# A change to a kernel

A Trainium2 kernel in raw Bass. Each change is traced through the code before it is run; then its result is given, and at the end why.

## The inputs

The reference program's inputs, by name, type and shape:

~~~text
x: float32 [3125, 64]
src: int32 [103125]
dst: int32 [103125]
edge_attr_3: float32 [103125, 3]
L0_gnn_W: float32 [64, 64]
L0_gnn_c: float32 [1]
L1_gnn_W: float32 [64]
L1_gnn_a: float32 [128]
L2_gnn_Wd1: float32 [3, 64]
L2_gnn_bd1: float32 [64]
L2_gnn_g1: float32 [64]
L2_gnn_b1: float32 [64]
L2_gnn_Wd2: float32 [64, 64]
L2_gnn_bd2: float32 [64]
L2_gnn_g2: float32 [64]
L2_gnn_b2: float32 [64]
L2_gnn_W1: float32 [64, 64]
L2_gnn_W2: float32 [64, 64]
L2_gnn_W3: float32 [64, 64]
L3_gnn_W1_l: float32 [64, 128]
L3_gnn_W1_r: float32 [64, 128]
L3_gnn_b1: float32 [128]
L3_gnn_W3_l: float32 [128, 64]
L3_gnn_W3_r: float32 [128, 64]
L3_gnn_b3: float32 [64]
~~~

## The kernel

This version passes the check below. Parts that the changes do not touch are left out, as marked.

~~~python
from contextlib import ExitStack
import concourse.bass as bass
import numpy as np
from concourse import mybir
P = 128
N = 3125
E = 103125
F = 64
NBK = -(-N // P)
NP = NBK * P
PADN = NP - 1
CT = 4
# ... lines 13 to 18 left out
SPANS = [(k * BANK, min(BANK, NP - k * BANK)) for k in range(-(-NP // BANK))]
# ... lines 20 to 38 left out
    def sem(name, pool_dma=False):
        if pool_dma:
            return nc.alloc_semaphore(name)
        used.append(ctx.enter_context(nc.semaphore(name)))
        return used[-1]
# ... lines 44 to 63 left out
        then = Count(dve, step)
# ... lines 65 to 92 left out
GW = 4
# ... lines 94 to 96 left out
def edge_tables(nc, d, k):
    with ExitStack() as ctx:
        sb, ps, sem = tools(nc, ctx)
# ... lines 100 to 108 left out
        cnt = sb("cnt", [P, 4], F32)
# ... lines 110 to 127 left out
        prod = sb("wd1_prod", [F, 10])
        gram = sb("wd1_gram", [P, 10])
        tps = ctx.enter_context(nc.psum_tensor("tps", [P, 2, 4, BANK], F32))
        loaded = sem("ends_loaded")
# ... lines 132 to 353 left out
        _, _, sem = tools(nc, ctx)
# ... lines 355 to 397 left out
W65 = F + 1
# ... lines 399 to 401 left out
        self.eng, self.sem, self.n, self.at = eng, sem, 0, {}
# ... lines 403 to 410 left out
def over_blocks(eng, body):
    with eng.Fori(0, NBK // 2) as h:
        body(h, 0)
        body(h, 1)
    body(NBK // 2, 0)
# ... lines 416 to 427 left out
def norm_sq(nc, then, out, v, sq, name=None):
    then(nc.vector.tensor_tensor(sq[:, :, :], v, v, ALU.mult))
    then(nc.vector.tensor_reduce(out, sq[:, :, :], AX.X, ALU.add), name)
def limit_norm(nc, then, v, nrm, t, lim, c2=None):
# ... lines 432 to 445 left out
    then(nc.vector.scalar_tensor_tensor(out=out, in0=out, scalar=0.5, in1=small, op0=ALU.mult, op1=ALU.subtract))
# ... lines 447 to 456 left out
def hyperbolic_nodes(nc, d, k):
    with ExitStack() as ctx:
        sb, ps, sem = tools(nc, ctx)
# ... lines 460 to 467 left out
        pt = ps("n_pt", [P, 7, BANK])
        loaded, dsem, asem = sem("l0_loaded"), sem("l0_dve"), sem("l0_act")
        turned, evac, prod, aug_turned, aug_evac = (sem(f"l0_{x}") for x in
# ... lines 471 to 474 left out
        with nc.Block() as block:
# ... lines 476 to 482 left out
            def _(dve):
# ... lines 484 to 523 left out
                for g in range(4):
                    dve.wait_ge(prod, g + 1)
                    lo, hi = 8 * g, min(NBK, 8 * g + 8)
# ... lines 527 to 559 left out
            def _(act):
# ... lines 561 to 564 left out
                def logs(name):
                    act.wait_ge(dsem, at_[name])
                    nc.scalar.activation(lnp, y, ACT.Ln, bias=1.0)
                    nc.scalar.activation(lnm, y, ACT.Ln, scale=-1.0, bias=1.0).then_inc(asem, 1)
# ... lines 569 to 574 left out
                for i, (a, w) in enumerate(SPANS):
                    act.wait_ge(turned, i + 1)
                    nc.scalar.copy(vt[:, a:a + w], pt[0:F, i, 0:w]).then_inc(evac, 1)
                root("t_sq")
                act.wait_ge(dsem, at_["tn"])
                nc.scalar.activation(th, pn, ACT.Tanh, scale=rc).then_inc(asem, 1)
                root("nu", nu)
                for i, (a, w) in enumerate(SPANS):
                    act.wait_ge(aug_turned, i + 1)
                    nc.scalar.copy(k["hT"][0:W66, 0, a:a + w], pt[0:W66, i, 0:w]).then_inc(aug_evac, 1)
                logs("y2")
                for i, (a, w) in enumerate(SPANS):
                    act.wait_ge(aug_turned, NS + i + 1)
                    nc.scalar.copy(k["hT"][0:W66, 1, a:a + w], pt[0:W66, i, 0:w]).then_inc(aug_evac, 1)
            @block.tensor
            def _(pe):
# ... lines 591 to 599 left out
                for g in range(4):
# ... lines 601 to 604 left out
                    last.then_inc(prod, 1)
# ... lines 606 to 612 left out
PARTS = ((0, 3), (3, len(SPANS)))
def columns(part):
    lo, hi = PARTS[part]
    return slice(SPANS[lo][0], SPANS[hi - 1][0] + SPANS[hi - 1][1])
def pair_distances(nc, d, k):
    with ExitStack() as ctx:
        sb, ps, sem = tools(nc, ctx)
# ... lines 620 to 625 left out
        top = sb("pd_top", [P, NP])
# ... lines 627 to 636 left out
        root, added, logs = ([sem(f"pd_{x}{c}") for c in range(2)] for x in ("root", "added", "logs"))
        lhs_ready, loaded, stored, fixed, penned, leasted = (
            [sem(f"pd_{x}{s}") for s in range(2)]
            for x in ("lhs_ready", "loaded", "stored", "fixed", "penned", "leasted"))
        prods, clipped, raised, lowered, topped = (
            sem(f"pd_{x}") for x in ("prods", "clipped", "raised", "lowered", "topped"))
# ... lines 643 to 646 left out
        with nc.Block() as block:
            @block.sync
            def _(sp):
                def load(h, s):
                    sp.wait_ge(penned[s], h)
                    sp.dma_start(half[:, s, :], d["halves"][bass.ds((2 * h + s) * P, P), :]).then_inc(loaded[s], 16)
                def store(h, s):
                    sp.wait_ge(fixed[s], h + 1)
                    sp.dma_start(d["near"][bass.ds((2 * h + s) * P, P), :], out[:, s, :]).then_inc(stored[s], 16)
# ... lines 656 to 676 left out
            def _(pe):
# ... lines 678 to 693 left out
                pe.wait_ge(topped, NBK)
# ... lines 695 to 706 left out
            def _(act):
                def roots(h, s):
                    n = 2 * h + s
                    for c in range(2):
                        cs = columns(c)
                        act.wait_ge(clipped, NS * n + PARTS[c][1])
                        nc.scalar.activation(root1[:, s, cs], m[:, s, cs], ACT.Sqrt, bias=1.0).then_inc(root[c], 1)
                        act.wait_ge(root[c], 2 * n + 1)
                        nc.scalar.sqrt(m[:, s, cs], m[:, s, cs]).then_inc(root[c], 1)
                def logarithms(h, s):
                    n = 2 * h + s
                    act.wait_ge(stored[s], 16 * h)
                    for c in range(2):
                        cs = columns(c)
                        act.wait_ge(added[c], n + 1)
                        nc.scalar.activation(out[:, s, cs], m[:, s, cs], ACT.Ln).then_inc(logs[c], 1)
# ... lines 723 to 730 left out
                nc.scalar.activation(topc[:, 1, :], topc[:, 0, :], ACT.Sqrt, bias=1.0).then_inc(top_rooted, 1)
# ... lines 732 to 735 left out
                for b in range(NBK):
                    act.wait_ge(row, b + 1)
                    nc.scalar.copy(k["toprow"][:, b * P:(b + 1) * P], dn[:, b % 2, 0:P]).then_inc(row_out, 1)
            @block.vector
            def _(dve):
# ... lines 741 to 749 left out
                def joined(h, s, c):
                    cs = columns(c)
                    dve.wait_ge(root[c], 2 * (2 * h + s) + 2)
                    V.tensor_tensor(m[:, s, cs], m[:, s, cs], root1[:, s, cs], ALU.add).then_inc(added[c], 1)
# ... lines 754 to 770 left out
                def lower(h, s):
                    n = 2 * h + s
                    dve.wait_ge(topped, n)
                    for i, (a, w) in enumerate(SPANS):
                        dve.wait_ge(raised, NS * n + i + 1)
                        V.tensor_tensor(top[:, a:a + w], top[:, a:a + w], dn[:, i, 0:w], ALU.min).then_inc(lowered, 1)
# ... lines 777 to 779 left out
                    V.tensor_tensor(top[:, here], top[:, here], own_least[:, s, :], ALU.min).then_inc(topped, 1)
# ... lines 781 to 786 left out
                V.memset(top[:, :], BIG).then_inc(top_far, 1)
# ... lines 788 to 831 left out
def near_sums(nc, d, k):
    with ExitStack() as ctx:
        sb, ps, sem = tools(nc, ctx)
        near = sb("ns_near", [P, 2, NP])
        cnt = sb("ns_cnt", [P, 2, NP])
        z = sb("ns_z", [P, 2, NP])
        w_ = sb("ns_w", [P, 2, NP])
        val = sb("ns_val", [P, 2, W65])
        acc = ps("ns_acc", [P, 7, BANK])
        near_loaded, cnt_loaded, zed, exped, val_ready, summed = (
            [sem(f"ns_{x}{s}") for s in range(2)]
            for x in ("near_loaded", "cnt_loaded", "zed", "exped", "val_ready", "summed"))
        weighed = [[sem(f"ns_weighed{s}_{c}") for c in range(2)] for s in range(2)]
        done = sem("ns_done")
        with nc.Block() as block:
            @block.sync
            def _(sp):
                def load(h, s):
                    rows = bass.ds((2 * h + s) * P, P)
                    sp.wait_ge(zed[s], 2 * h)
                    sp.dma_start(near[:, s, :], d["near"][rows, :]).then_inc(near_loaded[s], 16)
                    for c in range(2):
                        sp.wait_ge(weighed[s][c], h)
                    sp.dma_start(cnt[:, s, :], d["counts"][rows, :]).then_inc(cnt_loaded[s], 16)
                over_blocks(sp, load)
            @block.gpsimd
            def _(pool):
                def body(h, s):
                    pool.wait_ge(summed[s], 2 * h)
                    nc.gpsimd.tensor_copy(val[:, s, :].unsqueeze(1), k["val"][:, bass.ds(2 * h + s, 1), 0:W65])\
                      .then_inc(val_ready[s], 1)
                over_blocks(pool, body)
            @block.vector
            def _(dve):
                def less_top(h, s, c):
                    cs = columns(c)
                    dve.wait_ge(near_loaded[s], 16 * h + 16)
                    dve.wait_ge(weighed[s][c], h)
                    nc.vector.tensor_tensor(z[:, s, cs], near[:, s, cs], k["toprow"][:, cs],
                                            ALU.subtract).then_inc(zed[s], 1)
                def weigh(h, s, c):
                    cs = columns(c)
                    dve.wait_ge(cnt_loaded[s], 16 * h + 16)
                    dve.wait_ge(exped[s], 2 * h + c + 1)
                    dve.wait_ge(summed[s], 2 * h)
                    nc.vector.scalar_tensor_tensor(out=w_[:, s, cs], in0=z[:, s, cs], scalar=3e38, in1=cnt[:, s, cs],
                                                   op0=ALU.min, op1=ALU.mult).then_inc(weighed[s][c], 1)
                for c in range(2):
                    less_top(0, 0, c)
                with dve.Fori(0, NBK // 2) as h:
                    for s in range(2):
                        for c in range(2):
                            less_top(h + s, 1 - s, c)
                            weigh(h, s, c)
                for c in range(2):
                    weigh(NBK // 2, 0, c)
            @block.scalar
            def _(act):
                def body(h, s):
                    for c in range(2):
                        cs = columns(c)
                        act.wait_ge(zed[s], 2 * h + c + 1)
                        nc.scalar.activation(z[:, s, cs], z[:, s, cs], ACT.Exp, scale=k["cc"][:, 4:5]).then_inc(exped[s], 1)
                over_blocks(act, body)
                act.wait_ge(done, 1)
                for i, (a, w) in enumerate(SPANS):
                    nc.scalar.copy(k["sums"][0:W65, a:a + w], acc[0:W65, i, 0:w])
            @block.tensor
            def _(pe):
                zero_sums(nc, k, acc, W65)
# ... lines 902 to 910 stand in the diff
            last = nc.tensor.matmul(acc[0:W65, i, 0:w], val[:, s, :], w_[:, s, a:a + w],
                                    start=False, stop=False, skip_group_check=True)
        last.then_inc(summed[s], 1)
def elu(nc, then, act_exp, v, t):
    then(nc.vector.tensor_scalar(t, v, 0.0, None, ALU.min), "elu")
    act_exp()
    then(nc.vector.tensor_scalar(v, v, 0.0, -1.0, ALU.max, ALU.add))
    then(nc.vector.tensor_tensor(v, v, t, ALU.add))
def end_hyperbolic(nc, d, k):
    with ExitStack() as ctx:
        sb, ps, sem = tools(nc, ctx)
        v = sb("eh_v", [P, NBK, F])
        t = sb("eh_t", [P, NBK, F])
# ... lines 924 to 930 left out
        with nc.Block() as block:
            @block.tensor
            def _(pe):
                back_blocks(pe, nc, k, pb, k["sums"], W65, back)
            @block.vector
            def _(dve):
# ... lines 937 to 943 left out
                for g in range(4):
                    lo, hi = 7 * g, min(NBK, 7 * g + 7)
                    rows = pb[:, g, 0:(hi - lo) * W65].rearrange("p (b f) -> p b f", f=W65)
                    then(nc.vector.tensor_scalar(den[:, lo:hi], rows[:, :, F], 1e-16, None, ALU.add))
                    then(nc.vector.reciprocal(den[:, lo:hi], den[:, lo:hi]))
                    then(nc.vector.tensor_tensor(v[:, lo:hi, :], rows[:, :, 0:F],
                                                 den[:, lo:hi].unsqueeze(2).to_broadcast([P, hi - lo, F]), ALU.mult))
# ... lines 951 to 970 left out
            def _(act):
                at_ = steps["dve"]
                act.wait_ge(dsem, at_["elu"])
                nc.scalar.activation(t[:, :, :], t[:, :, :], ACT.Exp).then_inc(asem, 1)
# ... lines 975 to 977 left out
                nc.scalar.activation(th, zn, ACT.Tanh, scale=rc).then_inc(asem, 1)
                act.wait_ge(dsem, at_["var"])
                nc.scalar.sqrt(nr, t2).then_inc(asem, 1)
def take_edges(nc, d, k):
    with ExitStack() as ctx:
        sb, ps, sem = tools(nc, ctx)
# ... lines 984 to 988 left out
        copied, loaded, compared, reduced, summed, kept = (
            sem(f"te_{x}") for x in ("copied", "loaded", "compared", "reduced", "summed", "kept"))
        with nc.Block() as block:
# ... lines 992 to 1004 left out
            def _(dve):
# ... lines 1006 to 1009 left out
                dve.wait_ge(summed, 1)
                nc.vector.tensor_copy(k["unsorted"][:, :], fp[:, 0:1]).then_inc(kept, 1)
            @block.tensor
            def _(pe):
                pe.wait_ge(reduced, 1)
                nc.tensor.matmul(fp[:, 0:1], fall[:, :], k["ones"][:, 0:1], start=True, stop=True).then_inc(summed, 1)
def sort_edges(nc, d, k):
    with ExitStack() as ctx:
        sb, ps, sem = tools(nc, ctx)
# ... lines 1019 to 1028 left out
        before = sb("so_before", [P, P], F16)
        rest = sb("so_rest", [P, P], F16)
        all_ = sb("so_all", [P, P], F16)
        val = sb("so_val", [P, 5])
        vali = sb("so_vali", [P, 2], I32)
        pl = sb("so_pl", [P, 5], I32)
        acc = ps("so_acc", [P, 7, BANK])
        loaded, made, masks_ready, step, shifted = (
            sem(f"so_{x}") for x in ("loaded", "made", "masks_ready", "step", "shifted"))
# ... lines 1038 to 1042 left out
        with nc.Block() as block:
# ... lines 1044 to 1059 left out
                    def add(w, start):
                        for i, (a, n) in enumerate(SPANS):
                            last = nc.tensor.matmul(acc[:, i, 0:n], w, hot[:, a:a + n], start=start, stop=False,
                                                    skip_group_check=True)
                        return last
# ... lines 1065 to 1080 left out
            def _(pool):
                falls = pool.value_load(k["unsorted"][0:1, 0:1], min_val=0, max_val=EP)
                with pool.If(falls > 0):
# ... lines 1084 to 1093 left out
                    with pool.Fori(0, NT) as t:
                        pool.wait_ge(shifted, t + 1)
                        pool.sem_inc(opened, 1)
# ... lines 1097 to 1102 left out
            def _(dve):
                falls = dve.value_load(k["unsorted"][0:1, 0:1], min_val=0, max_val=EP)
                with dve.If(falls > 0):
# ... lines 1106 to 1110 left out
                    with dve.Fori(0, NT) as t:
                        dve.wait_ge(used, t)
                        TS(hot[:, :], k["iota16"][:, :], dsh[:, bass.ds(t, 1)], None, ALU.is_equal).then_inc(hots, 1)
# ... lines 1114 to 1119 left out
                    with dve.Fori(0, NT) as t:
                        dve.wait_ge(used, t + NT)
                        TS(hot[:, :], k["iota16"][:, :], dsh[:, bass.ds(t, 1)], None, ALU.is_equal).then_inc(hots, 1)
# ... lines 1123 to 1127 left out
                        V.tensor_reduce(place[:, bass.ds(t, 1)], tmp[:, :], AX.X, ALU.add).then_inc(step, 1)
# ... lines 1129 to 1149 left out
def counts(nc, d, k):
    with ExitStack() as ctx:
        sb, ps, sem = tools(nc, ctx)
# ... lines 1153 to 1161 left out
        acc = ps("acc", [P, 2 * GW, BANK])
# ... lines 1163 to 1171 left out
        with nc.Block() as block:
            @block.vector
            def _(dve):
# ... lines 1175 to 1182 left out
                with dve.Fori(0, NBATCH // RING) as h:
                    for s in range(RING):
# ... lines 1185 to 1189 left out
                        for i in range(BATCH):
                            TS(src_hot[:, s, i, 0:PART].unsqueeze(1), k["iota16"][:, 0:PART].unsqueeze(1),
                               k["col_key"][:, bass.ds(BATCH * b + i, 1)], None, ALU.is_equal).then_inc(hot, 1)
# ... lines 1193 to 1232 left out
            def _(act):
                act.wait_ge(nil_made, 2)
                with act.Fori(0, NGRP // 2) as h:
                    for s in range(2):
# ... lines 1237 to 1239 left out
                        act.sem_inc(passed, 1)
                        for i in range(GW):
                            bank = GW * s + i
                            ready = act.value_load(k["drops"][0:1, bass.ds(GW * g + i, 1)], min_val=RING + 1, max_val=NBATCH + RING)
                            act.wait_ge(used, ready)
                            act.sem_inc(passed, 1)
                            nc.scalar.copy(cbuf[:, s, i, 0:PART + 1], acc[:, bank, 0:PART + 1]).then_inc(drained[s], 1)
                            act.wait_ge(drained[s], GW * h + i + 1)
                            nc.scalar.copy(acc[:, bank, 0:PART + 1], none[:, :]).then_inc(cleared, 1)
                            if i == 0:
                                act.wait_ge(half_stored[s], 16 * h)
                                act.sem_inc(passed, 1)
                            nc.scalar.copy(half[:, s, i, :], cbuf[:, s, i, 0:PART]).then_inc(halved[s], 1)
            @block.sync
            def _(sp):
                with sp.Fori(0, NGRP // 2) as h:
                    for s in range(2):
                        sp.wait_ge(drained[s], GW * h + GW)
                        sp.dma_start(d["counts_part"][bass.ds((2 * h + s) * GW * P, GW * P), :]
# ... lines 1259 to 1261 left out
                        sp.sem_inc(passed, 1)
                        sp.dma_start(d["halves_part"][bass.ds((2 * h + s) * GW * P, GW * P), :]
# ... lines 1264 to 1269 left out
            def _(pool):
# ... lines 1271 to 1278 left out
                with pool.Fori(0, NGRP // 2) as h:
                    for s in range(2):
                        pool.wait_ge(drained[s], GW * h + GW)
                        G.tensor_copy(degp[:, bass.ds(GW * (2 * h + s), GW)].unsqueeze(2),
# ... lines 1283 to 1286 left out
def attention_rows(nc, d, k):
    with ExitStack() as ctx:
        sb, ps, sem = tools(nc, ctx)
# ... lines 1290 to 1294 left out
        sd = sb("ar_sd", [P, NBK])
        hT = sb("ar_hT", [F, NP])
        pt = ps("ar_pt", [P, 7, BANK])
        loaded, dsem, turned, evac, prod = (sem(f"ar_{x}") for x in ("loaded", "dve", "turned", "evac", "prod"))
        steps = {}
        with nc.Block() as block:
            @block.sync
            def _(sp):
                sp.dma_start(wrow[:, :], d["W1"].unsqueeze(0).to_broadcast([P, F])).then_inc(loaded, 16)
                sp.dma_start(a2row[:, :], d["a1"][F:2 * F].unsqueeze(0).to_broadcast([P, F])).then_inc(loaded, 16)
                sp.dma_start(a1[:, :], d["a1"][0:F].unsqueeze(1)).then_inc(loaded, 16)
            @block.vector
            def _(dve):
                then = Count(dve, dsem)
                steps["dve"] = then.at
                dve.wait_ge(loaded, 48)
                then(nc.vector.tensor_copy(a1b[:, :], a1[:, :].to_broadcast([F, P])))
                then(nc.vector.tensor_tensor(k["val"][:, :, 0:F], k["x"][:, :, :],
                                             wrow[:, :].unsqueeze(1).to_broadcast([P, NBK, F]), ALU.mult), "h")
# ... lines 1314 to 1321 stand in the diff
                turn_blocks(pe, nc, k, pt, k["val"], F, turned)
                pe.wait_ge(evac, 1)
                for i, (a, w) in enumerate(SPANS):
                    last = nc.tensor.matmul(pt[:, i, 0:w], a1b[:, :], hT[:, a:a + w], start=True, stop=True)
                last.then_inc(prod, 1)
            @block.scalar
            def _(act):
                act.wait_ge(turned, 1)
                for i, (a, w) in enumerate(SPANS):
                    last = nc.scalar.copy(hT[:, a:a + w], pt[0:F, i, 0:w])
                last.then_inc(evac, 1)
# ... lines 1333 to 1338 stand in the diff
        cnt = sb("ss_cnt", [P, 2, NP])
        z = sb("ss_z", [P, 2, NP])
# ... lines 1341 to 1359 stand in the diff
                def body(h, s):
                    pool.wait_ge(summed[s], 2 * h)
                    nc.gpsimd.tensor_copy(val[:, s, :].unsqueeze(1), k["val"][:, bass.ds(2 * h + s, 1), 0:W65])\
                      .then_inc(val_ready[s], 1)
# ... lines 1364 to 1420 stand in the diff
    with ExitStack() as ctx:
        sb, ps, sem = tools(nc, ctx)
        v = sb("ea_v", [P, NBK, F])
        t = sb("ea_t", [P, NBK, F])
        xT = sb("ea_xT", [F, NP])
        w123 = sb("ea_w123", [F, 3 * F])
        w23 = sb("ea_w23", [P, NBK, 2 * F])
        col = sb("ea_col", [P, 4, NBK])
        den, nr, t1, t2 = (col[:, i, :] for i in range(4))
        pb = ps("ea_pb", [P, 7, BANK])
        back, dsem, asem, loaded, turned, evac, prod, kept, stored = (
            sem(f"ea_{x}") for x in ("back", "dve", "act", "loaded", "turned", "evac", "prod", "kept",
                                     "stored"))
# ... lines 1434 to 1436 left out
        with nc.Block() as block:
            @block.sync
            def _(sp):
                for i, n in enumerate(("W2_1", "W2_2", "W2_3")):
# ... lines 1441 to 1445 left out
            def _(dve):
# ... lines 1447 to 1449 left out
                for g in range(4):
                    lo, hi = 7 * g, min(NBK, 7 * g + 7)
                    rows = pb[:, g, 0:(hi - lo) * W65].rearrange("p (b f) -> p b f", f=W65)
                    then(nc.vector.tensor_tensor(den[:, lo:hi], rows[:, :, F], k["is_pad"][:, lo:hi], ALU.add))
                    then(nc.vector.reciprocal(den[:, lo:hi], den[:, lo:hi]))
                    then(nc.vector.tensor_tensor(v[:, lo:hi, :], rows[:, :, 0:F],
                                                 den[:, lo:hi].unsqueeze(2).to_broadcast([P, hi - lo, F]), ALU.mult))
# ... lines 1457 to 1463 left out
            def _(act):
                at_ = steps["dve"]
                act.wait_ge(dsem, at_["elu"])
                nc.scalar.activation(t[:, :, :], t[:, :, :], ACT.Exp).then_inc(asem, 1)
                finish_norm(nc, act, dsem, at_, asem, nr, t2)
                act.wait_ge(turned, 1)
                for i, (a, w) in enumerate(SPANS):
                    last = nc.scalar.copy(xT[:, a:a + w], pb[0:F, i, 0:w])
                last.then_inc(evac, 1)
                for r in range(NROUND):
                    act.wait_ge(prod, r + 1)
# ... lines 1475 to 1486 left out
            def _(pe):
                back_blocks(pe, nc, k, pb, k["sums"], W65, back)
# ... lines 1489 to 1492 left out
                for r in range(NROUND):
# ... lines 1494 to 1499 left out
                    last.then_inc(prod, 1)
ROW = 2 * F
# ... lines 1502 to 1508 left out
def edge_softmax(nc, d, k):
    with ExitStack() as ctx:
        sb, ps, sem = tools(nc, ctx)
# ... lines 1512 to 1524 left out
        rows = sb("es_rows", [P, 2, CT, 2, ROW])
# ... lines 1526 to 1533 left out
        id_made, c_turned, c_copied, waited = (sem(f"es_{x}") for x in ("id_made", "c_turned", "c_copied", "waited"))
# ... lines 1535 to 1563 left out
        with nc.Block() as block:
            @block.gpsimd
            def _(pool):
                def body(h, s):
                    pool.wait_ge(idx_ready[s], 2 * h + 2)
                    pool.wait_ge(turned3[s], h)
                    pool.sem_inc(opened, 1)
                    for t in range(CT):
                        for half in range(2):
                            pool.indirect_dma_start(
                                got[:, s, t, half * 2 * F:(half + 1) * 2 * F], None, d["w23"],
                                bass.IndirectOffsetOnAxis(ap=idx[:, s, half, t:t + 1], axis=0)).then_inc(gathered[s], 16)
# ... lines 1576 to 1580 left out
            def _(sp):
                def load_attr(h, s):
                    c = 2 * h + s
                    sp.dma_start(attr[:, s, :], d["attrs"][:, bass.ds(c * BANK, BANK)]).then_inc(a_loaded[s], 16)
# ... lines 1585 to 1594 left out
                def store_counts(h, s):
# ... lines 1596 to 1598 left out
                    sp.sem_inc(passed, 1)
                    if s == 0:
                        sp.wait_ge(c_stored[1], 16 * h)
                        sp.sem_inc(passed, 1)
                    sp.dma_start(d["turned"][rows_, cols_], cout[:, s, 0:n * P]).then_inc(c_stored[s], 16)
                def store_rows(h, s):
                    c = 2 * h + s
                    sp.wait_ge(rows_out, 2 * c + 2 + 1)
                    sp.sem_inc(passed, 1)
                    for half in range(2):
                        r = (half * HT + c * CT) * P
                        sp.dma_start(d["rows"][bass.ds(r, CT * P), :].rearrange("(t p) w -> p t w", p=P),
                                     rows[:, s, :, half, :]).then_inc(stored[s], 16)
                def step(h, s, left):
                    c = 2 * h + s
                    if left >= 4:
                        sp.wait_ge(lin_a, c + 3)
                        sp.sem_inc(passed, 1)
# ... lines 1617 to 1621 left out
                    sp.sem_inc(passed, 1)
                    sp.dma_start(d["lg_plane"][:, bass.ds(c * BANK, BANK)], lg[:, s, :]).then_inc(tops_stored[s], 16)
                    sp.wait_ge(max_ready, c + 1)
                    sp.sem_inc(passed, 1)
# ... lines 1626 to 1629 left out
                    if left >= 3:
                        sp.wait_ge(c_turned, c + 1)
                        sp.sem_inc(passed, 1)
# ... lines 1633 to 1724 left out
            def _(dve):
# ... lines 1726 to 1731 left out
                def indices(h, s):
                    for half in range(2):
                        nc.vector.tensor_copy(
                            idx[:, s, half, :],
                            k["src_idx"][:, bass.ds(half * HT + (2 * h + s) * CT, CT)]).then_inc(idx_ready[s], 1)
# ... lines 1737 to 1783 left out
            def _(act):
# ... lines 1785 to 1788 left out
                def square(n, s):
                    act.wait_ge(lin_b, n + 1)
                    nc.scalar.activation(sq[:, :], pb[:, s, :], ACT.Square, bias=pc[:, 4:5]).then_inc(sqd, 1)
                def root(n):
                    act.wait_ge(var, n + 1)
                    nc.scalar.activation(rs[:, :], pv[:, :], ACT.Ln, bias=eps[:, 0:1]).then_inc(lned, 1)
                    act.wait_ge(lned, n + 1)
                    nc.scalar.activation(rs[:, :], rs[:, :], ACT.Exp, scale=-0.5).then_inc(rstd, 1)
# ... lines 1797 to 1849 left out
def end_edges(nc, d, k):
    with ExitStack() as ctx:
        sb, ps, sem = tools(nc, ctx)
# ... lines 1853 to 1869 left out
        both = sb("ee_both", [P, 2, F])
        pp = ps("ee_pp", [P, 4, BANK])
        dsem, asem, loaded, prods, iotad, summed, spread_tops = (
# ... lines 1873 to 1878 left out
        with nc.Block() as block:
# ... lines 1880 to 1885 left out
            def _(dve):
# ... lines 1887 to 1908 left out
                dve.wait_ge(summed, 1)
# ... lines 1910 to 1946 left out
            def _(pe):
# ... lines 1948 to 1951 left out
                nc.tensor.matmul(pp[:, 2, 0:1], k["ones"][:, :], there[:, :], start=True, stop=True).then_inc(summed, 1)
# ... lines 1953 to 1956 left out
            def _(pool):
                nc.gpsimd.iota(planei[:, :], pattern=[[1, 1]], base=0, channel_multiplier=EP // 2).then_inc(iotad, 1)
                pool.wait_ge(dsem, steps["dve"]["idx"])
                for b in range(NBK):
                    pool.indirect_dma_start(r[:, b, :], None, d["rows"],
                                            bass.IndirectOffsetOnAxis(ap=idx[:, b:b + 1], axis=0)).then_inc(gathered, 16)
                    if b == 4:
                        pool.wait_ge(dsem, steps["dve"]["spot"])
                        for got_, plane_ in ((tops, "top_plane"), (lasts, "lg_plane")):
                            pool.indirect_dma_start(got_[:, 0:1], None,
                                                    d[plane_].rearrange("p (e o) -> (p e) o", o=1),
                                                    bass.IndirectOffsetOnAxis(ap=spot[:, 0:1], axis=0)).then_inc(top_got, 16)
            @block.scalar
            def _(act):
                at_ = steps["dve"]
                act.wait_ge(dsem, at_["shifts"])
                nc.scalar.activation(a[:, :, :], a[:, :, :], ACT.Exp).then_inc(asem, 1)
                nc.scalar.activation(b_[:, :, :], b_[:, :, :], ACT.Exp).then_inc(asem, 1)
# ... lines 1975 to 1977 left out
FIVE = 5
# ... lines 1979 to 1993 left out
def sum_neighbours(nc, d, k, tag, val, agg):
    with ExitStack() as ctx:
        sb, ps, sem = tools(nc, ctx)
        cnt = sb(f"{tag}_cnt", [P, FIVE, NP])
        ct = sb(f"{tag}_ct", [P, FIVE, NP])
        ct16 = sb(f"{tag}_ct16", [P, FIVE, NP], BF16)
        parts = sb(f"{tag}_parts", [P, NBK, 3, F], BF16)
        tp = ps(f"{tag}_tp", [P, 3, BANK])
        acc = ps(f"{tag}_acc", [P, FIVE, BANK])
        loaded, turned, copied, summed, taken = (
            [sem(f"{tag}_{x}{s}") for s in range(FIVE)] for x in ("loaded", "turned", "copied", "summed", "taken"))
# ... lines 2005 to 2013 left out
        with nc.Block() as block:
            @block.scalar
            def _(act):
                def copies(small):
                    def load(h, s):
                        rows = bass.ds((FIVE * h + s) * P, P)
                        act.wait_ge((summed if small else turned)[s], (1 if small else NS) * h)
                        act.sem_inc(opened, 1)
                        act.dma_start((ct16 if small else cnt)[:, s, :],
                                      d["turned" if small else "counts"][rows, :]).then_inc(loaded[s], 16)
                    def copy(h, s):
                        act.wait_ge(summed[s], h)
# ... lines 2026 to 2041 left out
            def _(pe):
# ... lines 2043 to 2055 left out
                def sums(small):
                    def add(h, s):
                        if small:
                            pe.wait_ge(loaded[s], 16 * h + 16)
                        else:
                            pe.wait_ge(copied[s], NS * h + NS)
                        pe.wait_ge(taken[s], h)
                        for b in range(NBK):
                            if small:
                                out, at, v = acc[:, s, 0:3 * F], ct16, parts[:, b, :, :].rearrange("p q f -> p (q f)")
                            else:
                                out, at, v = acc[:, s, 0:F], ct, val[:, b, 0:F]
                            last = nc.tensor.matmul(out, at[:, s, b * P:(b + 1) * P], v,
                                                    start=(b == 0), stop=(b == NBK - 1))
                        last.then_inc(summed[s], 1)
# ... lines 2071 to 2077 left out
            def _(dve):
                V, TT = nc.vector, nc.vector.tensor_tensor
                def takes(small):
                    def take(h, s):
                        dve.wait_ge(summed[s], h + 1)
                        to = agg[:, bass.ds(FIVE * h + s, 1), :]
                        if not small:
                            V.tensor_copy(to, acc[:, s, 0:F].unsqueeze(1)).then_inc(taken[s], 1)
                            return
                        V.tensor_copy(to, acc[:, s, 2 * F:3 * F].unsqueeze(1)).then_inc(two, 1)
# ... lines 2088 to 2102 left out
        sb, ps, sem = tools(nc, ctx)
# ... lines 2104 to 2128 left out
def sage_hidden(nc, d, k):
    with ExitStack() as ctx:
        sb, ps, sem = tools(nc, ctx)
# ... lines 2132 to 2140 left out
        pt = ps("sh_pt", [P, 7, BANK])
        loaded, dsem, asem, turned, evac, prod, kept = (
            sem(f"sh_{x}") for x in ("loaded", "dve", "act", "turned", "evac", "prod", "kept"))
        steps = {}
        with nc.Block() as block:
# ... lines 2146 to 2153 left out
            def _(dve):
# ... lines 2155 to 2159 left out
                dve.wait_ge(prod, 1)
                for g in range(7):
                    lo, hi = 4 * g, min(NBK, 4 * g + 4)
# ... lines 2163 to 2175 left out
            def _(act):
# ... lines 2177 to 2185 left out
                act.wait_ge(prod, 2)
                for g in range(7):
                    lo, hi = 4 * g, min(NBK, 4 * g + 4)
# ... lines 2189 to 2193 left out
            def _(pe):
                at_ = steps["dve"]
                pe.wait_ge(loaded, 80)
                for r, (rows, w, name) in enumerate(((mxn, w1, "mxn"), (hid, w3, "hid"))):
# ... lines 2198 to 2203 left out
                    last.then_inc(prod, 1)
def sage_out(nc, d, k):
    with ExitStack() as ctx:
        sb, ps, sem = tools(nc, ctx)
# ... lines 2208 to 2211 left out
        loaded, dsem, asem, stored = (sem(f"so_{x}") for x in ("loaded", "dve", "act", "stored"))
# ... lines 2213 to 2241 left out
def graph_net_kernel(nc, d):
    for name, shape, dt in (("near", (NP, NP), F32),
                            ("counts_part", (NP * NPW, PART), F32), ("attrs", (8, EP // 2), F32),
                            ("halves_part", (NP * NPW, PART), BF16), ("turned", (NP, NP), BF16),
                            ("starts", (2, EP // 2 + 1), BF16), ("lg_plane", (P, EP // 2), F32), ("w23", (NP, 2 * F), F32), ("top_plane", (P, EP // 2), F32),
                            ("rows", (EP, ROW), F32), ("src", (EP,), I32), ("dst", (EP + 1,), I32),
                            ("attr8", (8, EP // 2), F32)):
        d[name] = nc.dram_tensor(name, shape, dt, kind="Internal").ap()
    d["counts"] = d["counts_part"].rearrange("(r q) n -> r (q n)", q=NPW)
    d["halves"] = d["halves_part"].rearrange("(r q) n -> r (q n)", q=NPW)
    k = {}
    with ExitStack() as ctx:
        def keep(stack, *what):
            for name, shape, dt in what:
                k[name] = stack.enter_context(nc.sbuf_tensor(name, shape, dt))
        keep(ctx, ("ident", [P, P], F32), ("ones", [P, P], F32), ("upper", [P, P], F32), ("zeros", [P, BANK], F32),
             ("ones16", [P, 2], F16), ("is_pad", [P, NBK], F32), ("half_sel", [2, P], F32),
             ("win_first", [P, 4], F32),
             ("src_idx", [P, NT + 2 * CT], I32), ("deg", [P, NBK], F32), ("x", [P, NBK, F], F32), ("cc", [P, 5], F32),
             ("unsorted", [1, 1], I32),
             ("many", [1, 1], I32), ("w1x", [P, NBK, F], F32), ("blk1", [8, P], F32), ("blk2", [P, P], F32),
             ("avg", [P, P], F32), ("pc", [P, 5], F32), ("eps", [P, 1], F32))
        with ExitStack() as build:
            keep(build, ("iota16", [P, NP], F16), ("iota_blk", [P, P], F16), ("iota_item", [P, NITEM], F32),
                 ("tile_no", [P, NG], F32))
            constants(nc, k)
            take_edges(nc, d, k)
            sort_edges(nc, d, k)
            keep(build, ("row_key", [P, NITEM], F16), ("col_key", [P, NITEM], F32), ("places", [1, NITEM], I32),
                 ("newest", [1, NBATCH], I32),
                 ("drops", [1, NW], I32))
# ... lines 2273 to 2279 stand in the diff
            pair_distances(nc, d, k)
            near_sums(nc, d, k)
            end_hyperbolic(nc, d, k)
            attention_rows(nc, d, k)
            score_sums(nc, d, k)
            end_attention(nc, d, k)
        edge_softmax(nc, d, k)
        end_edges(nc, d, k)
        keep(ctx, ("safe", [P, NBK, F], F32), ("inv_deg", [P, NBK], F32), ("agg", [P, NBK, F], F32),
             ("hr", [P, NBK, F], F32))
        sage_values(nc, d, k)
        sum_neighbours(nc, d, k, "n1", k["safe"], k["agg"])
        sage_hidden(nc, d, k)
# ... lines 2293 to 2299 left out
def kernel(**inputs):
# ... lines 2301 to 2308 left out
    x = np.ones((NP, F), np.float32)
# ... lines 2310 to 2325 left out
~~~

## The check

Each version is built for the chip and then run in the instruction-level simulator with its race detector on. The run must end, and the outputs must be finite and agree with the reference within bounds. A version can fail by a data race, a semaphore race, a deadlock, NaN or inf, wrong values, a read of memory that it has not written, or a refusal by the build. The simulator fills memory that was never written with NaN and refuses most reads of bytes that still belong to an earlier tile. The race detector takes semaphore waits and drains, with what follows from them, as order. Queue order serves between TensorE's matmuls and transposes, except in the row-tile case below; on another engine it does not order a compute instruction's write after an earlier compute instruction's read, whatever the distance. It also counts as data races, when nothing orders them, two engines on one PSUM bank and 32-partition quadrant, reads included; two matmuls from different row tiles of one tiling mode into one bank and quadrant; and two Pool instructions in which different Q7 cores both read or both write the same 16 partitions, the cores being counted from each operand's start partition. A wait on an engine's compute instruction covers its earlier compute instructions. Most reads of SBUF or PSUM bytes last written under another tensor's name are refused, padding included.

## Change 1, to the kernel above

~~~diff
--- before.py
+++ after.py
@@ -902,9 +902,9 @@
                 over_blocks(pe, lambda h, s: add_weighed(nc, pe, h, s, acc, val, w_, weighed, val_ready, summed))
                 nc.tensor.matmul(acc[0:1, 6, BANK - 1:BANK], k["zeros"][:, 0:1], k["zeros"][:, 0:1],
                                  start=False, stop=True, skip_group_check=True).then_inc(done, 1)
-def add_weighed(nc, pe, h, s, acc, val, w_, weighed, val_ready, summed):
+def add_weighed(nc, pe, h, s, acc, val, w_, weighed, val_ready, summed, parts=PARTS):
     pe.wait_ge(val_ready[s], h + 1)
-    for c, (lo, hi) in enumerate(PARTS):
+    for c, (lo, hi) in enumerate(parts):
         pe.wait_ge(weighed[s][c], h + 1)
         for i in range(lo, hi):
             a, w = SPANS[i]
@@ -1314,8 +1314,14 @@
                 then(nc.vector.tensor_tensor(sq[:, :, :], k["val"][:, :, 0:F],
                                              a2row[:, :].unsqueeze(1).to_broadcast([P, NBK, F]), ALU.mult))
                 then(nc.vector.tensor_reduce(sd[:, :], sq[:, :, :], AX.X, ALU.add))
-                then(nc.vector.tensor_scalar(k["sdst"][:, 0, :], sd[:, :], 0.8, None, ALU.mult))
-                then(nc.vector.tensor_scalar(k["sdst"][:, 1, :], sd[:, :], 0.2, None, ALU.mult))
+                then(nc.vector.tensor_copy(k["sdst"][:, 0, :], sd[:, :]))
+                then(nc.vector.tensor_scalar(k["sdst"][:, 1, :], sd[:, :], 0.8, None, ALU.mult))
+                then(nc.vector.tensor_scalar(k["sdst"][:, 2, :], sd[:, :], 0.2, None, ALU.mult))
+                dve.wait_ge(prod, 1)
+                for i in range(*BENT[1]):
+                    a, w = SPANS[i]
+                    nc.vector.tensor_scalar(k["fifth"][:, a - LATE.start:a - LATE.start + w], pt[:, i, 0:w], 0.2, None,
+                                            ALU.mult)
             @block.tensor
             def _(pe):
                 pe.wait_ge(dsem, steps["dve"]["h"])
@@ -1333,6 +1339,12 @@
                 act.wait_ge(prod, 1)
                 for i, (a, w) in enumerate(SPANS):
                     nc.scalar.copy(k["toprow"][:, a:a + w], pt[:, i, 0:w])
+BENT = ((0, 4), (4, len(SPANS)))
+def bent_columns(part):
+    lo, hi = BENT[part]
+    return slice(SPANS[lo][0], SPANS[hi - 1][0] + SPANS[hi - 1][1])
+LATE = bent_columns(1)
+NLATE = LATE.stop - LATE.start
 def score_sums(nc, d, k):
     with ExitStack() as ctx:
         sb, ps, sem = tools(nc, ctx)
@@ -1341,19 +1353,22 @@
         w_ = sb("ss_w", [P, 2, NP])
         val = sb("ss_val", [P, 2, W65])
         acc = ps("ss_acc", [P, 7, BANK])
-        loaded, relued, added, exped, val_ready, summed = (
-            [sem(f"ss_{x}{s}") for s in range(2)]
-            for x in ("loaded", "relued", "added", "exped", "val_ready", "summed"))
-        weighed = [[sem(f"ss_weighed{s}_{c}") for c in range(2)] for s in range(2)]
+        bent, val_ready, summed = ([sem(f"ss_{x}{s}") for s in range(2)] for x in ("bent", "val_ready", "summed"))
+        topped = [sem(f"ss_topped{s}") for s in range(2)]
+        loaded, exped, weighed = ([[sem(f"ss_{x}{s}_{c}") for c in range(2)] for s in range(2)]
+                                  for x in ("loaded", "exped", "weighed"))
         waited = sem("ss_waited")
         done = sem("ss_done")
         with nc.Block() as block:
             @block.sync
             def _(sp):
                 def load(h, s):
+                    rows = bass.ds((2 * h + s) * P, P)
                     for c in range(2):
+                        cs = bent_columns(c)
                         sp.wait_ge(weighed[s][c], h)
-                    sp.dma_start(cnt[:, s, :], d["counts"][bass.ds((2 * h + s) * P, P), :]).then_inc(loaded[s], 16)
+                        sp.sem_inc(waited, 1)
+                        sp.dma_start(cnt[:, s, cs], d["counts"][rows, cs]).then_inc(loaded[s][c], 16)
                 over_blocks(sp, load)
             @block.gpsimd
             def _(pool):
@@ -1364,57 +1379,58 @@
                 over_blocks(pool, body)
             @block.scalar
             def _(act):
-                def relu(h, s, c):
-                    cs = columns(c)
-                    act.wait_ge(weighed[s][c], h)
+                def bend(h, s):
+                    cs = bent_columns(0)
+                    act.wait_ge(weighed[s][0], h)
                     act.sem_inc(waited, 1)
-                    nc.scalar.activation(z[:, s, cs], k["toprow"][:, cs], ACT.Relu, scale=0.8,
-                                         bias=k["sdst"][:, 0, bass.ds(2 * h + s, 1)]).then_inc(relued[s], 1)
-                def exp(h, s, c):
-                    cs = columns(c)
-                    act.wait_ge(added[s], 2 * h + c + 1)
+                    nc.scalar.activation(z[:, s, cs], k["toprow"][:, cs], ACT.Prelu, alpha=0.2,
+                                         bias=k["sdst"][:, 0, bass.ds(2 * h + s, 1)]).then_inc(bent[s], 1)
+                def exp0(h, s):
+                    cs = bent_columns(0)
+                    act.wait_ge(bent[s], h + 1)
+                    nc.scalar.activation(z[:, s, cs], z[:, s, cs], ACT.Exp).then_inc(exped[s][0], 1)
+                def exp1(h, s):
+                    act.wait_ge(topped[s], h + 1)
                     act.sem_inc(waited, 1)
-                    nc.scalar.activation(z[:, s, cs], z[:, s, cs], ACT.Exp,
-                                         bias=k["sdst"][:, 1, bass.ds(2 * h + s, 1)]).then_inc(exped[s], 1)
-                for c in range(2):
-                    relu(0, 0, c)
+                    nc.scalar.activation(z[:, s, LATE], z[:, s, LATE], ACT.Exp,
+                                         bias=k["sdst"][:, 2, bass.ds(2 * h + s, 1)]).then_inc(exped[s][1], 1)
+                bend(0, 0)
                 with act.Fori(0, NBK // 2) as h:
                     for s in range(2):
-                        for c in range(2):
-                            relu(h + s, 1 - s, c)
-                            exp(h, s, c)
-                for c in range(2):
-                    exp(NBK // 2, 0, c)
+                        exp0(h, s)
+                        bend(h + s, 1 - s)
+                        exp1(h, s)
+                exp0(NBK // 2, 0)
+                exp1(NBK // 2, 0)
                 act.wait_ge(done, 1)
                 for i, (a, w) in enumerate(SPANS):
                     nc.scalar.copy(k["sums"][0:W65, a:a + w], acc[0:W65, i, 0:w])
             @block.vector
             def _(dve):
-                def add(h, s, c):
-                    cs = columns(c)
-                    dve.wait_ge(relued[s], 2 * h + c + 1)
-                    nc.vector.scalar_tensor_tensor(out=z[:, s, cs], in0=k["toprow"][:, cs], scalar=0.2, in1=z[:, s, cs],
-                                                   op0=ALU.mult, op1=ALU.add).then_inc(added[s], 1)
+                def top(h, s):
+                    dve.wait_ge(weighed[s][1], h)
+                    nc.vector.scalar_tensor_tensor(out=z[:, s, LATE], in0=k["toprow"][:, LATE],
+                                                   scalar=k["sdst"][:, 1, bass.ds(2 * h + s, 1)], in1=k["fifth"][:, :],
+                                                   op0=ALU.add, op1=ALU.max).then_inc(topped[s], 1)
                 def weigh(h, s, c):
-                    cs = columns(c)
-                    dve.wait_ge(exped[s], 2 * h + c + 1)
-                    dve.wait_ge(loaded[s], 16 * h + 16)
+                    cs = bent_columns(c)
+                    dve.wait_ge(exped[s][c], h + 1)
+                    dve.wait_ge(loaded[s][c], 16 * h + 16)
                     dve.wait_ge(summed[s], 2 * h)
                     nc.vector.scalar_tensor_tensor(out=w_[:, s, cs], in0=z[:, s, cs], scalar=3e38, in1=cnt[:, s, cs],
                                                    op0=ALU.min, op1=ALU.mult).then_inc(weighed[s][c], 1)
-                for c in range(2):
-                    add(0, 0, c)
+                top(0, 0)
                 with dve.Fori(0, NBK // 2) as h:
                     for s in range(2):
-                        for c in range(2):
-                            add(h + s, 1 - s, c)
-                            weigh(h, s, c)
-                for c in range(2):
-                    weigh(NBK // 2, 0, c)
+                        weigh(h, s, 0)
+                        top(h + s, 1 - s)
+                        weigh(h, s, 1)
+                weigh(NBK // 2, 0, 0)
+                weigh(NBK // 2, 0, 1)
             @block.tensor
             def _(pe):
                 zero_sums(nc, k, acc, W65)
-                over_blocks(pe, lambda h, s: add_weighed(nc, pe, h, s, acc, val, w_, weighed, val_ready, summed))
+                over_blocks(pe, lambda h, s: add_weighed(nc, pe, h, s, acc, val, w_, weighed, val_ready, summed, BENT))
                 nc.tensor.matmul(acc[0:1, 6, BANK - 1:BANK], k["zeros"][:, 0:1], k["zeros"][:, 0:1],
                                  start=False, stop=True, skip_group_check=True).then_inc(done, 1)
 def end_attention(nc, d, k):
@@ -2273,7 +2289,7 @@
             edge_tables(nc, d, k)
             counts(nc, d, k)
         with ExitStack() as dense:
-            keep(dense, ("val", [P, NBK, W65], F32), ("toprow", [P, NP], F32), ("sdst", [P, 2, NBK], F32),
+            keep(dense, ("val", [P, NBK, W65], F32), ("toprow", [P, NP], F32), ("sdst", [P, 3, NBK], F32), ("fifth", [P, NLATE], F32),
                  ("hT", [W66, 2, NP], F32))
             k["sums"] = k["hT"][:, 0, :]
             hyperbolic_nodes(nc, d, k)
~~~

### Trace

1. The hunks in order.
 - `add_weighed` takes a `parts` argument, default `PARTS`.
 - `attention_rows`, vector engine: three writes into `k["sdst"]` rows 0, 1, 2, then `dve.wait_ge(prod, 1)` and a loop over `BENT[1]` that reads `pt[:, i, 0:w]` in PSUM and writes `k["fifth"]`.
 - New module names `BENT`, `bent_columns`, `LATE`, `NLATE`.
 - `score_sums` declarations: `loaded`, `exped`, `weighed` indexed by slot and part; `bent`, `topped` new.
 - Sync: two loads per block row, one per part.
 - Scalar: `bend`, `exp0`, `exp1`. Vector: `top`, `weigh`. Tensor: passes `BENT`.
 - `keep`: `sdst` grows to three rows, `fifth` is added.

2. Numbers. NBK = 25, NP = 3200. `acc` and `pt` have seven banks, and the full span is 512 fp32, so SPANS is six spans of 512 and one of 128 at 3072. `BENT[1]` is (4, 7), `LATE` is 2048 to 3200 and NLATE = 1152. `fifth` indices are 0, 512, 1024 with widths 512, 512, 128, ending at 1152. All are in bounds. `BENT` and `LATE` are defined below `attention_rows`, but they are looked up when the function is called, after the module is loaded.

3. `sdst` arithmetic. Part 0 should be exp(leaky(top + sd)). `Prelu` with bias `sdst[0] = sd`, alpha 0.2, followed by `Exp`, gives it. Late part: max(top + 0.8 sd, 0.2 top), then exp with bias 0.2 sd. The exponent is max(top + sd, 0.2 (top + sd)), which is the same function. The values agree.

4. The new read in `attention_rows`. Is `pt` complete when the vector engine reads it? `last.then_inc(prod, 1)` sits on the matmul into bank 6, the last of seven, and a wait on it covers the earlier ones. So the data of banks 4, 5 and 6 has been written; the TensorE write against the vector read is closed.

5. Who else uses those banks after `prod` reaches 1? The scalar engine has `act.wait_ge(prod, 1)` and then, for all seven spans, `nc.scalar.copy(k["toprow"][:, a:a + w], pt[:, i, 0:w])`. Its trips are i = 0, 1, 2, 3, 4, 5, 6. The vector engine's trips are i = 4, 5, 6 on the same `pt[:, i, 0:w]`, all 128 partitions, therefore all four quadrants.

6. Does anything order the vector's read of bank 4 against the scalar's read of bank 4? Vector side: the only wait in front is `dve.wait_ge(prod, 1)`, an increment by TensorE. Scalar side: the only wait in front is the same `prod` value. The vector's new `tensor_scalar` instructions carry no increment, and the scalar copies carry none either. `dsem` increments come from instructions before the `prod` wait, so they cannot cover the vector's new reads. `evac` comes from scalar copies that precede the matmuls, so it says nothing about the `toprow` copies. The two groups hang from one event with no edge between them.

7. Is a pair of reads harmless? The Trainium skill's PSUM page says that two engines on one bank and quadrant at once raise `PSUM_COLLISION`, ScalarE read with VectorE read included, and that colliding reads return wrong data. The check counts the pair likewise. The scalar would typically be at bank 0 when the vector is at bank 4, but a likely time gap is not a wait. The finding stands for banks 4, 5 and 6. Before the change the vector engine had no PSUM read in this function's printed lines, so the hazard is new.

8. The `sdst` writes next to it: the `then` chain orders the reduce into `sd` before the copies in the same way as the lines they replace. `fifth` is written in full (1152 columns) in the `attention_rows` block and first read by `top` in the block of `score_sums`. The write has no increment; the `toprow` copies cross the same block boundary, whose closing code is not printed.

9. `score_sums`, scalar and vector hand-run. `bend(0,0)` waits for 0 and makes `bent[0]` = 1. Trip h=0, s=0: `exp0(0,0)` waits for 1; `bend(0,1)` waits for `weighed[1][0]` >= 0; `exp1(0,0)` waits for `topped[0]` >= 1, made by `top(0,0)`. Vector: `weigh(0,0,0)` needs `exped[0][0]` >= 1, `top(0,1)` needs 0, `weigh(0,0,1)` needs `exped[0][1]` >= 1. s=1: `bend(1,0)` needs `weighed[0][0]` >= 1, already issued ahead of it on the vector queue; `exp1(0,1)` needs `topped[1]` >= 1 from `top(0,1)`. No cycle appears.

10. Middle and last trips. h=5, s=1: `bend(6,0)` needs `weighed[0][0]` >= 6, reached by `weigh(5,0,0)`; `top(6,0)` needs `weighed[0][1]` >= 6, reached by `weigh(5,0,1)` ahead on the vector queue. The last loop trip, h=11, s=1, makes `bend(12,0)` and `top(12,0)`, then `exp0(12,0)`, `exp1(12,0)` and the two `weigh(12,0,·)` close. Rewriting `z[:, s, LATE]` in `top` follows `weighed[s][1]`, which follows the last read by `weigh`. `fifth` is only read.

11. Loads: `sp.wait_ge(weighed[s][c], h)` before each partial load. `loaded[s][c]` reaches 16h+16, with one DMA in flight per semaphore, because the previous one was awaited before `weighed` rose. `counts` is a view whose row is contiguous, so slices 0:2048 and 2048:3200 are in range. `waited` is now raised by two engines, and no printed wait reads it.

12. PE: `weighed[s][0]` covers columns 0 to 2048 and spans 0 to 3; part 1 covers 4 to 6. `summed` rises twice per block row, matching `summed[s] >= 2h`.

13. Legality and space. `scalar_tensor_tensor` has a `[P, 1]` scalar in SBUF, with inputs starting at partition 0. `fifth` and `sdst` add 4608 + 100 bytes per partition. The total in `pair_distances` cannot be formed, since its buffers are largely left out.

14. Weighing. The unordered PSUM reads of banks 4 to 6 in `attention_rows` are present on every schedule, and that function runs before `score_sums`. Nothing in the printed values or waits fails earlier. A build refusal over space or `Prelu` remains a small unverified chance. The forecast is a data race, on the PSUM bank shared by the scalar and vector engines.

Verdict before the run: it fails with a data race (chance of passing: 4 in 100).

### Result

The version failed with a data race.

~~~text
PsumBankConflict: PSUM bank conflict (core 0): Activation READ(ar_pt) and the earlier DVE READ(ar_pt) both use PSUM bank 4, partitions 0-31, and nothing orders them: the earlier instruction is DVE instruction #2072 and engine Activation is only synchronized with DVE instructions through #2066.
Prior Instruction I-3472 : DVE TensorScalarPtr wait:S[ar_prod]>=1 out=[dt.float32@fifth_set:[[1152, 128], [1, 512]]] in=[dt.float32@ar_pt_set+2048:[[3584, 128], [1, 512]], 0.2] op0=AluOpType.mult reverse0=False op1=AluOpType.bypass reverse1=False apply_transpose=False is_tensor_scalar_addr=False is_scalar_tensor_tensor=False is_tensor_tensor_scan=False negate_second_output=False 
Current Instruction I-3526 : ACT TensorCopy out=[dt.float32@toprow_set+2048:[[3200, 128], [1, 512]]] in=[dt.float32@ar_pt_set+2048:[[3584, 128], [1, 512]]] 
~~~

## Trying a fix

Steps 5 to 7 found this fault. The message's earlier DVE read of `ar_pt` at bank 4, I-3472 into `fifth_set`, waits only for `ar_prod`. The Activation copy into `toprow_set+2048`, I-3526, is synchronized with DVE through #2066, short of #2072.

~~~diff
--- before.py
+++ after.py
@@ -1318,5 +1318,5 @@
                 then(nc.vector.tensor_scalar(k["sdst"][:, 1, :], sd[:, :], 0.8, None, ALU.mult))
                 then(nc.vector.tensor_scalar(k["sdst"][:, 2, :], sd[:, :], 0.2, None, ALU.mult))
-                dve.wait_ge(prod, 1)
+                dve.wait_ge(evac, 2)
                 for i in range(*BENT[1]):
                     a, w = SPANS[i]
@@ -1339,5 +1339,6 @@
                 act.wait_ge(prod, 1)
                 for i, (a, w) in enumerate(SPANS):
-                    nc.scalar.copy(k["toprow"][:, a:a + w], pt[:, i, 0:w])
+                    last = nc.scalar.copy(k["toprow"][:, a:a + w], pt[:, i, 0:w])
+                last.then_inc(evac, 1)
 BENT = ((0, 4), (4, len(SPANS)))
 def bent_columns(part):
~~~

`evac` reaches 2 only after the last `toprow` copy, so the vector reads of banks 4 to 6 follow every scalar read. The second increment follows the `prod` wait, hence also `pe.wait_ge(evac, 1)`, so that wait stays safe, and no cycle arises. The build has already accepted the space. What remains is `score_sums`, which the first run did not reach: `Prelu` in the simulator, and the block boundary that `fifth` crosses. Chance of passing: 88 in 100.

The patched version stopped with an error in the simulator.

~~~text
NotImplementedError: the simulator doesn't model ACTIVATE function Prelu
~~~

### A second try, on top of the first

The conflict on `ar_pt` is gone: the first cause held, and a second fault that it hid now shows. The simulator does not model `Prelu`, which the change put into `bend`. This repair computes the early part's leaky value with functions that the kernel already ran. With x = top + sd, leaky(x) = 0.8 relu(x) + 0.2 x, which is 0.2 (4 relu(x) + top) + 0.2 sd. `bend` therefore becomes `Relu` with the same bias, the vector engine adds four times that to `toprow`, and `exp0` takes scale 0.2 and the 0.2 sd bias from `sdst` row 2. Widening `fifth` to all 3200 columns would also do, but costs 8192 more bytes per partition. The late part and the new split stay. `Prelu` stands at no other printed line.

~~~diff
--- before.py
+++ after.py
@@ -1356,5 +1356,5 @@
         acc = ps("ss_acc", [P, 7, BANK])
         bent, val_ready, summed = ([sem(f"ss_{x}{s}") for s in range(2)] for x in ("bent", "val_ready", "summed"))
-        topped = [sem(f"ss_topped{s}") for s in range(2)]
+        topped, added = ([sem(f"ss_{x}{s}") for s in range(2)] for x in ("topped", "added"))
         loaded, exped, weighed = ([[sem(f"ss_{x}{s}_{c}") for c in range(2)] for s in range(2)]
                                   for x in ("loaded", "exped", "weighed"))
@@ -1385,10 +1385,12 @@
                     act.wait_ge(weighed[s][0], h)
                     act.sem_inc(waited, 1)
-                    nc.scalar.activation(z[:, s, cs], k["toprow"][:, cs], ACT.Prelu, alpha=0.2,
+                    nc.scalar.activation(z[:, s, cs], k["toprow"][:, cs], ACT.Relu,
                                          bias=k["sdst"][:, 0, bass.ds(2 * h + s, 1)]).then_inc(bent[s], 1)
                 def exp0(h, s):
                     cs = bent_columns(0)
-                    act.wait_ge(bent[s], h + 1)
-                    nc.scalar.activation(z[:, s, cs], z[:, s, cs], ACT.Exp).then_inc(exped[s][0], 1)
+                    act.wait_ge(added[s], h + 1)
+                    act.sem_inc(waited, 1)
+                    nc.scalar.activation(z[:, s, cs], z[:, s, cs], ACT.Exp, scale=0.2,
+                                         bias=k["sdst"][:, 2, bass.ds(2 * h + s, 1)]).then_inc(exped[s][0], 1)
                 def exp1(h, s):
                     act.wait_ge(topped[s], h + 1)
@@ -1409,4 +1411,9 @@
             @block.vector
             def _(dve):
+                def add(h, s):
+                    cs = bent_columns(0)
+                    dve.wait_ge(bent[s], h + 1)
+                    nc.vector.scalar_tensor_tensor(out=z[:, s, cs], in0=z[:, s, cs], scalar=4.0, in1=k["toprow"][:, cs],
+                                                   op0=ALU.mult, op1=ALU.add).then_inc(added[s], 1)
                 def top(h, s):
                     dve.wait_ge(weighed[s][1], h)
@@ -1422,8 +1429,10 @@
                                                    op0=ALU.min, op1=ALU.mult).then_inc(weighed[s][c], 1)
                 top(0, 0)
+                add(0, 0)
                 with dve.Fori(0, NBK // 2) as h:
                     for s in range(2):
                         weigh(h, s, 0)
                         top(h + s, 1 - s)
+                        add(h + s, 1 - s)
                         weigh(h, s, 1)
                 weigh(NBK // 2, 0, 0)
~~~

In each trip `add` for the next row follows `weigh(h, s, 0)`, while `bend` for it follows `exp0(h, s)` and precedes `exp1(h, s)`, so no cycle closes. The next increment of `bent` waits for `weighed`, and that of `added` for a later `bend`, so neither races. Two semaphores are added, likely within the limit. Rounding changes slightly. The main risk is a fault in `score_sums` that the simulator has not reached before. Chance of passing: 86 in 100.

The patched version passed the check.

The pass confirms the `evac` order and the `Relu` form together; the first patch alone did not pass, the second was not run without the first, and the patched version was not run on a chip. It cures the bank conflict. Each vector read now waits for all seven `toprow` copies, more than its own bank needs, so that overlap is given up. The one-pass `Prelu` is lost too: the early part has a vector pass again. The split and the late part stay.

## Why change 1 failed

The rule is in the check and in the Trainium skill's PSUM page: two engines on one bank and 32-partition quadrant collide, reads included. Before the change only the scalar engine read `pt` after `prod`, so no wait between readers was needed.

The second rule is the simulator's: it does not model `Prelu`, and no reordering helps against that. The second patch only avoids that limit of the simulator; no run showed a fault of `Prelu` on a chip.

A chip is exposed to the first fault: that page measured ScalarE-read with VectorE-read collisions, with wrong data and status 1004, when the two overlap in time. Whether they overlap here was not run.

The trace in hindsight. The forecast was right, and by the right cause: steps 5 to 7 decided it and hold.

Step 7's "typically be at bank 0 when the vector is at bank 4" is a guess about timing and carries no weight. Step 8 rested on the unprinted block boundary and step 13 on unlisted buffers. The build accepted the version, `Prelu` and space included. Step 14 left a small chance for a build refusal; what `Prelu` met, once the conflict was gone, was a refusal by the simulator.

The failing version stopped in `attention_rows`, so its `score_sums` schedule, steps 9 to 12, was not run as written. The patched version ran that schedule with an `add` put in, and the write and read of `fifth` across the block boundary, and passed.

To carry over. When a second engine is given a read of a PSUM tile that another engine already evacuates, check, for each bank and 32-partition quadrant that both read, that something orders the two readers; a shared wait on the producing matmul orders neither against the other.
